# A change to a kernel

A Trainium2 kernel in raw Bass. Each change is traced through the code before it is run; then its result is given, and at the end why.

## The inputs

The reference program's inputs, by name, type and shape:

~~~text
x: float32 [6250, 32]
src: int32 [100000]
dst: int32 [100000]
edge_attr3_2x32: float32 [100000, 2, 32]
edge_attr_2: float32 [100000, 2]
edge_attr_3: float32 [100000, 3]
L0_gnn_W1a: float32 [32, 64]
L0_gnn_b1a: float32 [64]
L0_gnn_W2a: float32 [64, 64]
L0_gnn_b2a: float32 [64]
L0_gnn_W1b: float32 [64, 64]
L0_gnn_b1b: float32 [64]
L0_gnn_W2b: float32 [64, 32]
L0_gnn_b2b: float32 [32]
L1_gnn_W1: float32 [32, 32]
L1_gnn_b1: float32 [32]
L1_gnn_W2s: float32 [32, 64]
L1_gnn_b2s: float32 [64]
L1_gnn_W2d: float32 [32, 64]
L1_gnn_b2d: float32 [64]
L1_gnn_attn: float32 [1, 2, 32]
L2_gnn_weight: float32 [4, 4, 32, 32]
L3_gnn_stn1_w: float32 [125, 1, 64]
L3_gnn_stn1_b: float32 [64]
L3_gnn_stn2_w: float32 [125, 64, 64]
L3_gnn_stn2_b: float32 [64]
L3_gnn_stn3_w: float32 [64, 64]
L3_gnn_stn3_b: float32 [64]
L3_gnn_stn4_w: float32 [64, 3]
L3_gnn_stn4_b: float32 [3]
L3_gnn_conv_w: float32 [125, 32, 32]
L3_gnn_conv_b: float32 [32]
~~~

## The kernel

This version passes the check below. Parts that the changes do not touch are left out, as marked.

~~~python
from contextlib import ExitStack, contextmanager
import concourse.bass as bass
import concourse.mybir as mybir
import numpy as np
F32 = mybir.dt.float32
BF16 = mybir.dt.bfloat16
I32 = mybir.dt.int32
ALU = mybir.AluOpType
ACT = mybir.ActivationFunctionType
AX = mybir.AxisListType
N, E = 6250, 100000
D_IN, D_HID, HEADS = 32, 64, 2
K3 = 125
P = 128
# ... lines 15 to 17 left out
LO = 128
NB = -(-N // LO)
KEYS = NB + 1
NN = NB * LO
LAST = N - (NB - 1) * LO
T = 8
G = 104
QUADS = G // 4
# ... lines 26 to 29 left out
SLO, DLO, UV, UVW, SRC, DST, DPOS, HEAD = 0, 1, 2, 4, 7, 8, 9, 10
S_W = HEAD + D_HID
D_W = S_W + 3 * D_IN // 2
NODE = DLO
# ... lines 34 to 39 left out
    def sem(self, name):
        s = self.nc.alloc_semaphore(name=f"{name}_{self.nc.next_id()}")
        self.made.append(s)
        return s
    def sems(self, *names):
        return [self.sem(n) for n in names]
@contextmanager
def phase(nc):
    ph = Phase(nc)
    with ExitStack() as ctx:
        ph.ctx = ctx
# ... lines 51 to 55 left out
        self.eng, self.sem, self.n = eng, sem, 0
    def after(self, ins):
        ins.then_inc(self.sem, 1)
        self.n += 1
        self.eng.wait_ge(self.sem, self.n)
# ... lines 61 to 66 left out
    def again(self):
        self.eng.sem_clear(self.sem)
        self.n = 0
# ... lines 70 to 72 left out
        self.of = [ph.sems(f"{name}{b}a", f"{name}{b}b") for b in range(buffers)]
        self.seen = ph.sem("paced")
# ... lines 75 to 81 left out
    def wait(self, eng, b, groups):
        eng.wait_ge(self.of[b][0], groups * (16 * self.HALF))
        eng.sem_inc(self.seen, 1)
        eng.wait_ge(self.of[b][1], groups * (16 * self.HALF))
# ... lines 86 to 88 left out
        self.of = sb(k, ph, "spare", [LO, T, self.WIDTH])
        self.cleared, self.seen = ph.sems("cleared", "spared")
    def begin(self, pool):
        pool.sem_inc(self.cleared, T // 2)
    def again(self, pool, g, t):
        if t % (T // 2) == 0:
            pool.sem_inc(self.seen, 1)
            pool.wait_ge(self.cleared, g * (T // 2) + (t + T // 2) // 2)
            pool.sem_inc(self.seen, 1)
# ... lines 98 to 100 left out
def sb(k, ph, name, shape, dt=F32):
    ctx = ph.ctx if ph is not None else k.ctx
    return ctx.enter_context(k.nc.sbuf_tensor(f"{name}_{k.nc.next_id()}", shape, dt))
def pb(k, ph, name, shape, dt=F32):
    return ph.ctx.enter_context(k.nc.psum_tensor(f"{name}_{k.nc.next_id()}", shape, dt))
def dram(k, name, shape, dt=F32):
    return k.nc.dram_tensor(f"{name}_{k.nc.next_id()}", shape, dt).ap()
# ... lines 108 to 127 left out
def across(ap, n=128):
    return ap.unsqueeze(0).broadcast_to([n, ap.shape[0]])
def window(ap, offset, dims):
    return bass.AP(ap.tensor, ap.offset + offset, [list(ap.ap[0]), *[list(d) for d in dims]])
def last(ap, n):
    return ap.unsqueeze(len(ap.shape)).broadcast_to([*ap.shape, n])
def tiles(g):
    return bass.ds(g * T, T)
def load_blocks(k, eng, table, g):
    eng.reg_load(k.registers[eng.engine], table[0:1, bass.ds(g * T + LEAD, T)])
def block_of(k, eng, t):
    return eng.snap(k.registers[eng.engine][t], min_val=0, max_val=NB - 1)
def blocks_of(k, eng):
    return [block_of(k, eng, t) for t in range(T)]
def at_block(ap, v):
    return ap[:, bass.ds(v, 1), :].rearrange("p a f -> p (a f)")
# ... lines 144 to 148 left out
    def __init__(self, k, ph, rows=None):
        self.k = k
        self.rows = sb(k, ph, "rows", [LO, T, LO], BF16) if rows is None else rows
        self.of = pb(k, ph, "column16", [LO, LO, T], BF16)
# ... lines 153 to 164 left out
def one_hot(dve, out, column16, lo):
    return dve.tensor_tensor(out, column16, mid(lo, LO), ALU.is_equal)
def constants_phase(k, weights, x):
    nc = k.nc
    k.column = sb(k, None, "column", [LO, LO])
    k.column_less = sb(k, None, "column_less", [LO, 8])
    k.lane = sb(k, None, "lane", [LO, 1])
    k.eighth = sb(k, None, "eighth", [LO, 1])
    k.ident = sb(k, None, "ident", [LO, LO])
    k.ident16 = sb(k, None, "ident16", [LO, LO], BF16)
# ... lines 175 to 183 left out
        made, own, cleared, loaded = ph.sems("made", "own", "cleared", "loaded")
        with nc.Block() as block:
            @block.gpsimd
            def _(pool):
                nc.gpsimd.iota(col_i[:], pattern=[[1, LO]], base=0, channel_multiplier=0).then_inc(made, 1)
                nc.gpsimd.iota(lane_i[:], pattern=[[1, 1]], base=0, channel_multiplier=1).then_inc(made, 1)
                nc.gpsimd.iota(diff_i[:], pattern=[[1, LO]], base=0, channel_multiplier=-1).then_inc(made, 1)
# ... lines 191 to 225 left out
        self.of = stn2_w, conv_w, tent_w
# ... lines 227 to 234 left out
        stn2_w, conv_w, tent_w = self.of
# ... lines 236 to 251 left out
        now = bass.ds(i * self.step, self.step)
# ... lines 253 to 273 left out
    def one_hots(self, k, dve, g, b, column=None):
        column = k.column[:, 0:KEYS] if column is None else column
        at = self.key[:, bass.ds(g * T, T), :].rearrange("p t a -> p (t a)")
# ... lines 277 to 280 left out
def fill_rows(eng, rows, tile, sem, n, count=1):
    parts = rows.rearrange("(n p t) f -> n p (t f)", p=LO, t=FILL)[bass.ds(n, count)].rearrange("n p f -> p n f")
    of = tile[:].rearrange("p t f -> p (t f)")
# ... lines 284 to 293 left out
        loaded, own, drawn, filled, hot, counted, cleared, weighed = ph.sems(
            "loaded", "own", "drawn", "filled", "hot", "counted", "cleared", "weighed")
# ... lines 296 to 298 left out
            def _(sp):
                sp.wait_ge(cleared, 1)
                for n, of in enumerate((src, dst)):
                    edge_loads(sp, raw[n], of, 1, loaded)
                for to, of, width in ((uv_s, uv, 2), (uvw_s, uvw, 3)):
                    edge_loads(sp, to[:].rearrange("p t f -> p (t f)"), of.rearrange("e f -> (e f)"), width, loaded)
                sp.wait_ge(loaded, 128)
                k.table_w.load(sp, weighed)
                sp.wait_ge(weighed, 16 * TableWeights.LOADS)
            @block.scalar
            def _(act):
                act.wait_ge(drawn, 1)
                for n in range(FILLS):
                    fill_rows(act, s_rows, empty, filled, n)
                act.wait_ge(loaded, 128)
                nc.scalar.copy(s.head[:, :, UV:UVW], uv_s[:])
                nc.scalar.copy(s.head[:, :, UVW:SRC], uvw_s[:])
                act.wait_ge(filled, 16 * FILLS)
# ... lines 317 to 356 left out
    rows = G
# ... lines 358 to 364 left out
        numbered, own, ready, stored, loaded, cleared = ph.sems(
            "numbered", "own", "ready", "stored", "loaded", "cleared")
        with nc.Block() as block:
            @block.gpsimd
            def _(pool):
                nc.gpsimd.iota(tile_i[:], pattern=[[1, T]], base=0, channel_multiplier=T).then_inc(numbered, 1)
# ... lines 371 to 397 left out
            def _(sp):
                sp.wait_ge(ready, 1)
                for n in range(2):
                    sp.dma_start(lists[n].rearrange("(p t) -> p t", t=T), found_i[:, n, :]).then_inc(stored, 16)
                sp.wait_ge(stored, 32)
                sp.wait_ge(cleared, 2)
                for n, to in enumerate((k.of_src, k.of_dst)):
                    sp.dma_start(to[:, LEAD:LEAD + G * T], lists[n].unsqueeze(0)).then_inc(loaded, 16)
                sp.wait_ge(loaded, 32)
# ... lines 407 to 419 left out
        hot, ranked, own, placed, headed, seen, fetched, drawn, filled, split, stored = ph.sems(
            "hot", "ranked", "own", "placed", "headed", "seen", "fetched", "drawn", "filled", "split", "stored")
# ... lines 422 to 542 left out
    def __init__(self, k, ph, count=T, room=None):
# ... lines 544 to 546 left out
        part = lambda first, width: room[:, first * count:(first + width) * count]
# ... lines 548 to 552 left out
    def cell(self, dve, c, at):
        frac, rest = self.side[:, :, 1, :], self.side[:, :, 0, :]
        c.after(dve.tensor_scalar(frac, at, 4.0, None, ALU.mult))
        floor_clipped(dve, c, frac, self.whole[:], (self.q_i[:], self.q[:], self.over[:]), 3)
        c.after(dve.tensor_tensor(frac, frac, self.whole[:], ALU.subtract))
        c.after(dve.tensor_scalar(rest, frac, -1.0, 1.0, ALU.mult, ALU.add))
    def index(self, dve, c, node, index):
        whole, flat = self.whole, self.flat[:]
        c.after(dve.tensor_scalar(self.upper[:], whole[:, :, 2], 1.5, 73.0, ALU.is_gt, ALU.mult))
        c.after(dve.tensor_tensor(self.upper[:], self.upper[:], whole[:, :, 2], ALU.add))
        for scale, of, more in ((10.0, node, whole[:, :, 0]), (5.0, flat, whole[:, :, 1]), (3.0, flat, self.upper[:])):
            c.after(dve.scalar_tensor_tensor(flat, of, scale, more, ALU.mult, ALU.add))
        c.after(dve.tensor_copy(index, flat))
    def corners(self, dve, c, weights):
        side, count = self.side, self.count
        c.after(dve.tensor_tensor(self.pair[:], last(side[:, :, :, 1], 2),
                                  side[:, :, :, 2].unsqueeze(2).broadcast_to([LO, count, 2, 2]), ALU.mult))
        c.after(dve.tensor_tensor(weights.rearrange("p t (a b) -> p t a b", a=2), last(side[:, :, :, 0], 4),
                                  self.pair[:].rearrange("p t b d -> p t (b d)").unsqueeze(2).broadcast_to([LO, count, 2, 4]), ALU.mult))
# ... lines 572 to 576 left out
        self.pos, self.cell, self.q, self.over = (sb(k, ph, n, [LO, count, 2]) for n in ("pos", "cell", "q", "over"))
        self.q_i = sb(k, ph, "q_i", [LO, count, 2], I32)
        self.tent = sb(k, ph, "tent", [LO, count, 2, 2])
        self.flat = sb(k, ph, "flat", [LO, count])
    def cells(self, dve, c, uv, node, index):
        q, over, cell, flat = self.q[:], self.over[:], self.cell[:], self.flat[:]
# ... lines 583 to 595 left out
    def corners(self, dve, c, weights):
        c.after(dve.tensor_tensor(weights.rearrange("p t (a b) -> p t a b", a=2), last(self.tent[:, :, :, 0], 2),
                                  self.tent[:, :, :, 1].unsqueeze(2).broadcast_to([LO, self.count, 2, 2]), ALU.mult))
def zeros(k):
    return mid(k.zero16[:], 4)
def clear_sums(k, acc_p, banks):
    for n in range(banks):
        m = k.nc.tensor.matmul(acc_p[:, n, :], k.zero16[:], zeros(k), start=True, stop=False)
    return m
# ... lines 605 to 611 left out
        row = [sb(k, ph, "row", [LO, T, D_W]) for _ in range(4)]
        hot16 = [sb(k, ph, "hot16", [LO, LO, T], BF16) for _ in range(2)]
        hot_s = [sb(k, ph, "hot_s", [LO, T, LO]) for _ in range(2)]
        turned_s = sb(k, ph, "turned_s", [LO, T, LO], BF16)
# ... lines 616 to 621 left out
        turned_p = pb(k, ph, "turned_p", [LO, T, LO], BF16)
        feat_p = pb(k, ph, "feat_p", [LO, T, LO])
        sum_p = [pb(k, ph, f"sum_p{b}", [LO, 2, 512]) for b in range(2)]
        hot, based, own, turned, copied, widened, picked, joined, summed, ready, seen = ph.sems(
            "hot", "based", "own", "turned", "copied", "widened", "picked", "joined", "summed", "ready", "seen")
        loaded = [ph.sem(f"loaded{b}") for b in range(4)]
# ... lines 628 to 633 left out
            def _(sp):
                with sp.Fori(0, QUADS) as i:
                    for b in range(4):
                        g = i * 4 + b
                        scattered.wait(sp, b, i)
                        sp.sem_inc(ready, 1)
                        sp.wait_ge(based, i * 4 + b)
                        sp.sem_inc(ready, 1)
                        sp.dma_start(row[b][:, :, 0:S_W], group(s_rows, g)).then_inc(loaded[b], 16)
# ... lines 643 to 742 left out
        row = [sb(k, ph, "row", [LO, T, D_W]) for _ in range(4)]
        hot_d = [sb(k, ph, "hot_d", [LO, LO, T], BF16) for _ in range(2)]
        acc_p = pb(k, ph, "acc_p", [LO, 7, 512])
        acc = acc_p[:].rearrange("p a (h f) -> p (a h) f", f=2 * D_IN)
        lo_now = [sb(k, ph, "lo_now", [LO, T], BF16) for _ in range(2)]
        column16 = columns(k, ph)
        hot, kept, summed, ready, seen, own = ph.sems("hot", "kept", "summed", "ready", "seen", "own")
        loaded = [ph.sem(f"loaded{b}") for b in range(4)]
        with nc.Block() as block:
            @block.sync
            def _(sp):
                with sp.Fori(0, QUADS) as i:
                    for b in range(4):
                        sp.wait_ge(summed, i * 4 + (b + 1))
                        sp.sem_inc(ready, 1)
                        sp.wait_ge(kept, i * 8 + (2 * b + 2))
                        sp.sem_inc(ready, 1)
                        sp.dma_start(row[b][:], group(d_rows, i * 4 + b)).then_inc(loaded[b], 16)
# ... lines 761 to 775 left out
            def _(act):
                act.sem_inc(kept, 8)
                with act.Fori(0, QUADS) as i:
                    for b in range(4):
                        act.wait_ge(loaded[b], i * 16 + 16)
                        act.sem_inc(seen, 1)
                        to = tiles(i * 4 + b)
                        nc.scalar.copy(k.lo_d[:, to], row[b][:, :, DLO]).then_inc(kept, 1)
                        nc.scalar.copy(k.src_d[:, to], row[b][:].bitcast(I32)[:, :, SRC]).then_inc(kept, 1)
# ... lines 785 to 807 left out
        self.bias = sb(k, ph, "bias", [onwards * self.C, 1] if across_nodes else [LO, self.C]) if self.biases else None
# ... lines 809 to 819 left out
        for of in self.biases:
# ... lines 821 to 828 left out
def dense_phase(k, src, K, layers, finish, behind=None, shelf=None):
    nc = k.nc
    S = len(layers) - 1
# ... lines 832 to 852 left out
        turned, back, taken, own, cleared, weighed, ready = ph.sems("turned", "back", "taken", "own", "cleared", "weighed", "ready")
        shelved, stored, storing = ph.sems("shelved", "stored", "storing")
        copied = [ph.sem(f"copied{s}") for s in range(S + 1)]
        made = [ph.sem(f"made{s}") for s in range(S)]
        lowered = [ph.sem(f"lowered{s}") for s in range(S)]
        exped = [ph.sem(f"exped{s}") for s in range(S)]
# ... lines 859 to 997 left out
        to = dest[:, first:first + count, :]
# ... lines 999 to 1003 left out
        now, over = slice(first, first + count), rest[:, 0:count, :]
        part = lambda n: to[:, now, n * C:(n + 1) * C]
# ... lines 1006 to 1013 left out
        to = dest[:, first:first + count, :]
# ... lines 1015 to 1019 left out
        to = dest[:, first:first + count, :]
# ... lines 1021 to 1026 left out
        own = ph.sem("own")
        with nc.Block() as block:
            @block.vector
            def _(dve):
                body(dve, Chain(dve, own), ph)
# ... lines 1032 to 1040 left out
        own, ready, rooted = ph.sems("own", "ready", "rooted")
# ... lines 1042 to 1056 left out
            def _(act):
                act.wait_ge(ready, 1)
                nc.scalar.activation(root[:], var[:], ACT.Sqrt).then_inc(rooted, 1)
def elu_phase(k, v, C, bias=None, degree=None):
# ... lines 1061 to 1063 left out
        own, ready, exped = ph.sems("own", "ready", "exped")
        with nc.Block() as block:
            @block.vector
            def _(dve):
                c = Chain(dve, own)
                mean_and_bias(dve, c, v, C, bias, degree, d)
                dve.tensor_scalar(low[:], v[:], 0.0, None, ALU.min).then_inc(ready, 1)
                dve.wait_ge(exped, 1)
                c.after(dve.tensor_scalar(v[:], v[:], 0.0, -1.0, ALU.max, ALU.add))
                dve.tensor_tensor(v[:], v[:], low[:], ALU.add)
            @block.scalar
            def _(act):
                act.wait_ge(ready, 1)
                nc.scalar.activation(low[:], low[:], ACT.Exp).then_inc(exped, 1)
# ... lines 1078 to 1086 left out
    def __init__(self, k, ph, src, K, weights, C, rows, side, wide, piece, table, tail=None, shared=False, banks=5, zs=2):
        self.k, self.src, self.K, self.C, self.rows, self.side = k, src, K, C, rows, side
        self.wide, self.step, self.tail, self.piece = wide, wide - 1, tail, piece
        self.cells = (side - 1) // self.step
# ... lines 1091 to 1105 left out
        self.now = [sb(k, ph, "now", [LO, 3, self.copies, K], BF16) for _ in range(2)]
        self.rest = [sb(k, ph, "rest", [LO, K]) for _ in range(2)]
        self.turned = [sb(k, ph, "turned", [LO, len(self.stacks), LO], BF16) for _ in range(2)]
        self.z = [sb(k, ph, "z", [LO, min(rows, piece * most) * self.cells * self.unit]) for _ in range(zs)]
        self.turned_p = pb(k, ph, "turned_p", [LO, 8, LO], BF16)
        self.made_p = [pb(k, ph, f"made_p{n}", [LO, 512]) for n in range(self.banks)]
        self.taken, self.seen, self.flipped, self.copied, self.made, self.weighed = ph.sems(
            "taken", "seen", "flipped", "copied", "made", "weighed")
        self.ready, self.waited, self.asked = ph.sems("ready", "waited", "asked")
# ... lines 1115 to 1119 left out
        for to, of in zip(self.weights, self.weights_of):
# ... lines 1121 to 1127 left out
        cells, unit = self.cells, self.unit
        to = self.flat[:, bass.ds(g, 1), :].rearrange("p a (c r u) -> p (a c) r u", c=cells, r=self.rows)
# ... lines 1130 to 1219 left out
            def _(sp):
                table.sync(sp)
                table.finish(sp)
# ... lines 1223 to 1242 left out
            def _(act):
                table.begin_copies(act)
                with act.Fori(0, NB // 2) as i:
                    for b in range(2):
                        table.scalar(act, i * 2 + b, b, i)
                table.scalar(act, NB - 1, 0, NB // 2, more=False)
# ... lines 1249 to 1258 left out
class PairTable:
    PAIRS, PARTS = NB // 2, 25
    STEPS = 2 * PARTS
    BANKS, ZS, PIECE = 4, 4, 5
# ... lines 1263 to 1363 left out
class Convolution:
    WIDE, SPAN, CELLS = 3, 20, 2
# ... lines 1366 to 1373 left out
class Indices:
# ... lines 1375 to 1381 left out
    def put_part(self, dve, of, part, b):
        dve.sem_inc(self.seen, 1)
        dve.tensor_copy(self.now[b][:], of[:, part * T:part * T + T]).then_inc(self.ready, 1)
# ... lines 1385 to 1402 left out
def second_sum_phase(k, table, dest, making):
    nc = k.nc
    with phase(nc) as ph:
        column16 = columns(k, ph)
        got = [sb(k, ph, "got", [LO, T, 3 * D_HID], BF16) for _ in range(4)]
        hot_d = [sb(k, ph, "hot_d", [LO, LO, T], BF16) for _ in range(2)]
        sum_p = [pb(k, ph, f"sum_p{b}", [LO, T, D_HID]) for b in range(2)]
        hot, summed, own, seen = ph.sems("hot", "summed", "own", "seen")
        gathered = Landings(ph, "gathered", 4)
        indices = Indices(k, ph, k.src_d)
        other = PairTable(k, ph, *making)
        spare = Spare(k, ph)
        with nc.Block() as block:
            @block.gpsimd
            def _(pool):
                spare.begin(pool)
                with pool.Fori(0, QUADS) as i:
                    for b in range(4):
                        pool.wait_ge(indices.ready, i * 4 + (b + 1))
                        pool.sem_inc(seen, 1)
                        gather(pool, got, table, indices, i, b, gathered, spare=spare)
            @block.vector
            def _(dve):
# ... lines 1426 to 1430 left out
                def group_of(i, b):
                    g, b2 = i * 4 + b, b % 2
                    one_hot(dve, hot_d[b2][:], column16[:], k.lo_d[:, tiles(g)]).then_inc(hot, 1)
                    load_blocks(k, dve, k.of_dst, g - 1)
                    now = blocks_of(k, dve)
                    dve.wait_ge(summed, g + 1)
# ... lines 1437 to 1451 left out
                dve.wait_ge(summed, G + 1)
# ... lines 1453 to 1456 left out
            def sums(pe, i, b):
                g, b2 = i * 4 + b, b % 2
                pe.wait_ge(hot, g + 1)
                gathered.wait(pe, b, i + 1)
# ... lines 1461 to 1464 left out
                m.then_inc(summed, 1)
            @block.sync
            def _(sp):
                other.sync(sp)
            @block.tensor
            def _(pe):
                nc.tensor.matmul(sum_p[1][:].rearrange("p t f -> p (t f)"), k.zero16[:], zeros(k),
                                 start=True, stop=True).then_inc(summed, 1)
# ... lines 1473 to 1475 left out
                with pe.Fori(0, other.PAIRS) as i:
                    for b in range(4):
# ... lines 1478 to 1480 left out
                        sums(pe, i, b)
                other.multiply(pe, other.PAIRS, range(other.PARTS), 1)
                for i in range(other.PAIRS, QUADS):
                    for b in range(4):
                        sums(pe, i, b)
            @block.scalar
            def _(act):
                other.scalar(act)
# ... lines 1489 to 1509 stand in the diff
        held_p = pb(k, ph, "held_p", [LO, 512])
# ... lines 1511 to 1521 stand in the diff
                with pool.Fori(0, QUADS) as i:
# ... lines 1523 to 1528 stand in the diff
                c = Chain(dve, own)
                column.begin(dve)
                cells(dve, c, 0)
# ... lines 1532 to 1599 stand in the diff
        self.C = C
    def corner(self, g, a, b, d, n):
        C, span = self.C, Convolution.SPAN
        return window(g[:], (a * 15 + b * 3 + d) * C, [(span * C, T), (C, n), (1, C)])
    PART = T // 2
    def some(self, g, part, at, dims):
        span = Convolution.SPAN
        return window(g[:], (part * self.PART * span + at) * self.C, dims)
    def part(self, dve, c, at, weights, msg, part):
        C, tile = self.C, (Convolution.SPAN * self.C, self.PART)
        now = slice(part * self.PART, (part + 1) * self.PART)
        for n in range(4):
            v = self.some(at, part, n // 2 * 15 + n % 2 * 3, [tile, (C, 2), (1, C)])
            m = dve.tensor_tensor(v, v, last(weights[:, now, 2 * n:2 * n + 2], C), ALU.mult)
        c.after(m)
        for a in range(2):
            to = self.some(at, part, a * 15, [tile, (3 * C, 2), (1, C)])
            m = dve.tensor_tensor(to, to, self.some(at, part, a * 15 + 1, [tile, (3 * C, 2), (1, C)]), ALU.add)
# ... lines 1618 to 1627 left out
def spline_phase(k, conv, dest):
    nc = k.nc
    C = conv.C
    with phase(nc) as ph:
        got = [sb(k, ph, "got", [LO, T, conv.SPAN * C]) for _ in range(4)]
        msg = [sb(k, ph, "msg", [LO, T, C]) for _ in range(4)]
        hot_s = [sb(k, ph, "hot_s", [LO, T, LO]) for _ in range(4)]
        hot16 = [sb(k, ph, "hot16", [LO, LO, T], BF16) for _ in range(4)]
        acc_p = pb(k, ph, "acc_p", [LO, 4, 512])
        acc = acc_p[:].rearrange("p a (h f) -> p (a h) f", f=C)
# ... lines 1638 to 1640 left out
        column = PsumColumns(k, ph, prod[:].bitcast(BF16)[:, :, 0:2, :].rearrange("p t c f -> p t (c f)"))
        hot, based, weighed, widened, summed, own, seen = ph.sems("hot", "based", "weighed", "widened", "summed", "own", "seen")
        gathered = Landings(ph, "gathered", 4)
        indices = Indices(k, ph, k.spline_i, 4)
        corners = Corners(C)
        spare = Spare(k, ph)
        with nc.Block() as block:
            @block.gpsimd
            def _(pool):
                spare.begin(pool)
                with pool.Fori(0, QUADS) as i:
                    for b in range(4):
                        pool.wait_ge(indices.ready, i * 4 + (b + 1))
                        pool.sem_inc(seen, 1)
                        if b == 0:
                            pool.wait_ge(summed, i * 4 + 2)
# ... lines 1657 to 1659 left out
            def _(dve):
# ... lines 1661 to 1664 left out
                dve.sem_inc(based, 2)
                with dve.Fori(0, QUADS) as i:
                    c.again()
                    for b in range(4):
                        g, b2 = i * 4 + b, b % 2
                        gathered.wait(dve, b, i + 1)
# ... lines 1671 to 1680 left out
            def _(act):
                with act.Fori(0, QUADS) as i:
                    for b in range(4):
                        g = i * 4 + b
                        act.wait_ge(based, g + 1)
                        nc.scalar.copy(weight[b % 2], k.spline_w[:, tiles(g), :]).then_inc(weighed, 1)
                        act.wait_ge(hot, g + 1)
                        nc.scalar.copy(hot_s[b][:], hot16[b][:].rearrange("p l t -> p t l")).then_inc(widened, 1)
            @block.tensor
            def _(pe):
                column.turn(pe)
                clear_sums(k, acc_p, 4).then_inc(summed, 6)
                with pe.Fori(0, QUADS) as i:
                    for b in range(4):
                        g = i * 4 + b
                        load_blocks(k, pe, k.of_src, g)
                        now = blocks_of(k, pe)
# ... lines 1698 to 1716 left out
def score_phase(k, table, feat, d_rows, a):
    nc = k.nc
    H = T * HEADS
    with phase(nc) as ph:
# ... lines 1721 to 1758 left out
        with nc.Block() as block:
            @block.sync
            def _(sp):
                with sp.Fori(0, QUADS) as i:
                    for b in range(4):
                        sp.wait_ge(stored[b], i * 32)
                        sp.sem_inc(fetched, 1)
                        sp.dma_start(prod[b][:], group(d_rows, i * 4 + b)[:, :, HEAD:S_W]).then_inc(loaded[b], 16)
            @block.gpsimd
            def _(pool):
                nc.gpsimd.iota(row_i[:], pattern=[[1, 1]], base=0, channel_multiplier=1).then_inc(prepared, 1)
                spare.begin(pool)
                with pool.Fori(0, QUADS) as i:
                    for b in range(4):
                        pool.wait_ge(indices.ready, i * 4 + (b + 1))
                        pool.sem_inc(seen, 1)
                        gather(pool, got, table, indices, i, b, gathered, spare=spare)
# ... lines 1776 to 1850 left out
            def base(pe, g):
                load_blocks(k, pe, k.of_dst, g)
                now = blocks_of(k, pe)
# ... lines 1854 to 1878 left out
            def _(pe):
# ... lines 1880 to 1882 left out
                nc.tensor.matmul(top_p[:], k.zero16[:], zeros(k), start=True, stop=True).then_inc(summed, 1)
                pe.sem_inc(started, 1)
                pe.wait_ge(summed, 1)
# ... lines 1886 to 1890 left out
                with pe.Fori(0, G // 8) as i:
                    for b in range(8):
# ... lines 1893 to 1895 left out
                        nc.tensor.transpose(e_p[:, 0:LO], e16[:].rearrange("p s h -> p (s h)"), k.ident16[:]).then_inc(e_turned, 1)
# ... lines 1897 to 1910 left out
            def copies(act, b, g, count):
                act.wait_ge(turned, g + 1)
                act.wait_ge(stored[b], count)
                act.sem_inc(seen, 1)
                nc.scalar.copy(turned16[b][:], turned_p[:]).then_inc(copied, 1)
                nc.scalar.copy(turned_s[:], turned_p[:]).then_inc(copied, 1)
            def exps_of(act, g, b):
                act.wait_ge(lessened, g + 1)
                nc.scalar.activation(a.exps[:, tiles(g), :], z[:], ACT.Exp)
                nc.scalar.activation(top_exp[b % 2][:, 1], z[:], ACT.Exp).then_inc(exped, 1)
            def keep_maxima(act, g, b):
                act.wait_ge(maxed, g + 1)
                act.sem_inc(seen, 1)
                nc.scalar.copy(a.tops[:, tiles(g), :], top_exp[b % 2][:, 0]).then_inc(kept, 1)
            @block.scalar
            def _(act):
                act.sem_inc(kept, 1)
                for g in range(2):
                    act.wait_ge(turned, g + 1)
                    nc.scalar.copy(turned16[g][:], turned_p[:]).then_inc(copied, 1)
                    nc.scalar.copy(turned_s[:], turned_p[:]).then_inc(copied, 1)
                with act.Fori(0, QUADS) as i:
                    for b in range(4):
                        g = i * 4 + b
                        act.wait_ge(e_turned, g + 1)
                        nc.scalar.copy(e_t[:], e_p[:, 0:LO]).then_inc(e_copied, 1)
# ... lines 1937 to 1942 left out
                        act.dma_start(group(a.turned, g), turned16[b][:]).then_inc(stored[b], 16)
# ... lines 1944 to 1946 left out
                for b in range(4):
                    act.wait_ge(stored[b], QUADS * 32)
def factors_phase(k, lists, a):
    nc = k.nc
    M = G * T
    with phase(nc) as ph:
        block_i, block_f = sb(k, ph, "block_i", [LO, M], I32), sb(k, ph, "block_f", [LO, M + 2])
# ... lines 1954 to 1960 stand in the diff
            return window(x, (M - 1) * HEADS + h if backwards else h, [(-HEADS if backwards else HEADS, M)])
        with nc.Block() as block:
            @block.sync
            def _(sp):
                sp.dma_start(block_i[:], across(lists[1])).then_inc(loaded, 16)
            @block.vector
            def _(dve):
                c = Chain(dve, own)
                tops, sums = groups_late(a.tops, "tops"), groups_late(a.sums, "sums")
                dve.memset(block_f[:, 0:1], -1.0)
                dve.memset(block_f[:, M + 1:], -1.0)
                dve.wait_ge(loaded, 16)
# ... lines 1973 to 1982 left out
                c.after(dve.tensor_tensor(less[:], tops, less[:], ALU.subtract))
                dve.sem_inc(ready, 1)
                dve.wait_ge(exped, 1)
                c.after(dve.tensor_tensor(part[:], less[:], sums, ALU.mult))
# ... lines 1987 to 1992 left out
                c.after(dve.tensor_tensor(down[:], down[:], part[:], ALU.subtract))
                c.after(dve.tensor_tensor(part[:], up[:], down[:], ALU.add))
                c.after(dve.tensor_scalar(part[:], part[:], 1e-9, None, ALU.max))
                c.after(dve.reciprocal(part[:], part[:]))
                c.after(dve.tensor_tensor(part[:], part[:], less[:], ALU.mult))
# ... lines 1998 to 2005 stand in the diff
    with phase(nc) as ph:
        prod = [sb(k, ph, "prod", [LO, T, D_HID]) for _ in range(4)]
        turned16 = [sb(k, ph, "turned16", [LO, T, LO], BF16) for _ in range(2)]
        hot_d = [sb(k, ph, "hot_d", [LO, T, LO]) for _ in range(2)]
# ... lines 2010 to 2013 left out
        factor_p = [pb(k, ph, f"factor_p{b}", [LO, 512]) for b in range(2)]
        acc_p = pb(k, ph, "acc_p", [LO, 4, 512])
        acc = acc_p[:].rearrange("p a (h f) -> p (a h) f", f=D_IN)
        picked, weighed, exped, based_d, summed_d, hot_made, own, fetched, seen = ph.sems(
            "picked", "weighed", "exped", "based_d", "summed_d", "hot_made", "own", "fetched", "seen")
        loaded = [ph.sem(f"loaded{b}") for b in range(4)]
        turned = [ph.sem(f"turned{b}") for b in range(2)]
        per_head = lambda x: x[:].rearrange("p t (h f) -> p (t h) f", h=HEADS)
        got = [sb(k, ph, "got", [LO, T, conv.SPAN * C]) for _ in range(2)]
        hot_s = [sb(k, ph, "hot_s", [LO, T, LO]) for _ in range(2)]
# ... lines 2024 to 2026 left out
        hot, based_s, summed_s, asked, stepped = ph.sems("hot", "based_s", "summed_s", "asked", "stepped")
        asked_p, fetched_a = ph.sems("asked_p", "fetched_a")
        gathered = Landings(ph, "gathered", 2)
        indices = Indices(k, ph, None, 2)
        spline, corners = Spline(k, ph, 4 * T, k.src_d[:].bitcast(F32)), Corners(C)
        weight, index = sb(k, ph, "weight", [LO, 4 * T, 8]), sb(k, ph, "index", [LO, 4 * T], I32)
        def cells(dve, c, i):
            head = k.head_s[:, bass.ds(i * (4 * T), 4 * T), :]
            spline.cell(dve, c, head[:, :, UVW:SRC])
            spline.index(dve, c, head[:, :, NODE], index[:])
        with nc.Block() as block:
            @block.sync
            def _(sp):
                with sp.Fori(0, QUADS) as i:
                    for b in range(4):
                        g, b2 = i * 4 + b, b % 2
                        sp.wait_ge(picked, g + 1)
                        sp.sem_inc(fetched, 1)
                        sp.dma_start(turned16[b2][:], group(a.turned, g)).then_inc(turned[b2], 16)
                        sp.wait_ge(based_d, g + 1)
                        sp.sem_inc(fetched, 1)
                        sp.dma_start(prod[b][:], group(a.prods, g)).then_inc(loaded[b], 16)
            @block.gpsimd
            def _(pool):
                with pool.Fori(0, G // 2) as i:
                    for b in range(2):
                        def half(n):
                            pool.wait_ge(indices.ready, i * 4 + (2 * b + n + 1))
                            pool.sem_inc(asked, 1)
                        gather(pool, got, conv.table, indices, i, b, gathered, half)
            @block.tensor
            def _(pe):
                clear_sums(k, acc_p, 4).then_inc(summed_d, 1)
                pe.sem_inc(picked, 2)
                nc.tensor.matmul(sum_p[1][:].rearrange("p t f -> p (t f)"), k.zero16[:], zeros(k),
                                 start=True, stop=True).then_inc(summed_s, 1)
                def sums(g, b2):
                    load_blocks(k, pe, k.of_dst, g)
                    now = blocks_of(k, pe)
# ... lines 2066 to 2091 left out
            def _(dve):
                c = Chain(dve, own)
                def sums_and_softmax(g, b):
                    ex, b2 = prod[b % 4], b % 2
                    load_blocks(k, dve, k.of_src, g)
                    now = blocks_of(k, dve)
# ... lines 2098 to 2111 left out
                    made = c.step(dve.tensor_tensor(per_head(ex), per_head(ex), last(total[:], D_IN), ALU.mult))
# ... lines 2113 to 2156 left out
            def _(act):
# ... lines 2158 to 2175 left out
                with act.Fori(0, QUADS) as i:
                    steps.again()
                    for b in range(4):
# ... lines 2179 to 2183 left out
                        at = per_head(prod[b])
                        for n in range(H):
                            m = nc.scalar.activation(at[:, n, :], at[:, n, :], ACT.Exp, bias=below[b2][:, n:n + 1],
                                                     scale=alpha[b2][:, n:n + 1])
# ... lines 2188 to 2198 left out
def gin_layers(k, s_rows, d_rows, making):
    nc, w, n, xs = k.nc, k.w, k.dense_w, k.xs
    with layer(k):
        b = sb(k, None, "b", [LO, NB, D_HID])
        with layer(k):
# ... lines 2204 to 2206 left out
            with layer(k):
                h16 = sb(k, None, "h16", [LO, NB, LO], BF16)
                sums = sb(k, None, "sums", [LO, NB, K3 + 1])
# ... lines 2210 to 2255 left out
def last_layers(k, conv, t32):
    w, xs = k.w, k.xs
    with layer(k):
        y = sb(k, None, "y", [LO, NB, D_IN])
        with layer(k):
# ... lines 2261 to 2264 left out
            t16 = sb(k, None, "t16", [LO, NB, D_IN], BF16)
# ... lines 2266 to 2276 left out
def program(nc, x, src, dst, edge_attr3_2x32, edge_attr_2, edge_attr_3, W1a, b1a, W2a, b2a, W1b, b1b, W2b, b2b,
# ... lines 2278 to 2282 left out
    with ExitStack() as ctx:
        k.ctx = ctx
        weights = {
            "attn": across(attn.rearrange("a h f -> (a h f)")), "stn1_b": across(stn1_b), "stn2_b": across(stn2_b),
            "conv_b": across(conv_b),
# ... lines 2288 to 2295 left out
        k.table_w = TableWeights(k, stn2_w, conv_w, tent_w)
        k.of_src, k.of_dst = (sb(k, None, n, [1, LEAD + G * T + T], I32) for n in ("of_src", "of_dst"))
        lists = [dram(k, "blocks", [G * T], I32) for _ in range(2)]
        s_rows, d_rows = dram(k, "s_rows", [SLOTS, S_W]), dram(k, "d_rows", [SLOTS, D_W])
        with layer(k):
            s = Sorter(k)
            load_phase(k, s, src, dst, edge_attr_2, edge_attr_3, s_rows)
            starts_phase(k, s, lists)
            place_phase(k, s, edge_attr3_2x32.rearrange("e h f -> (e h f)"), s_rows, d_rows)
# ... lines 2305 to 2310 stand in the diff
        def clear(dve, c, ph):
            dve.memset(k.head_s[:, G * T:, :], 0.0)
            dve.memset(k.lo_d[:, G * T:], -1.0)
            dve.memset(k.lo_s[:, G * T:], -1.0)
            dve.memset(k.src_d[:, G * T:], 0)
# ... lines 2316 to 2325 left out
        k.spline_w = sb(k, None, "spline_w", [LO, G * T, 8])
        k.spline_i = sb(k, None, "spline_i", [LO, (G + AHEAD + 1) * T], I32)
# ... lines 2328 to 2335 left out
                def _(sp):
                    full = (NB - 1) * LO
                    sp.dma_start(out[0:full].rearrange("(j p) f -> p j f", p=LO), k.xs[:, 0:NB - 1, :]).then_inc(stored, 16)
                    sp.dma_start(out[full:N], k.xs[0:LAST, NB - 1, :]).then_inc(stored, 16)
                    sp.wait_ge(stored, 32)
# ... lines 2341 to 2360 left out
~~~

## The check

Each version is built for the chip and then run in the instruction-level simulator with its race detector on. The run must end, and the outputs must be finite and agree with the reference within bounds. A version can fail by a data race, a semaphore race, a deadlock, NaN or inf, wrong values, a read of memory that it has not written, or a refusal by the build. The simulator fills memory that was never written with NaN and refuses most reads of bytes that still belong to an earlier tile.

## Change 1, to the kernel above

~~~diff
--- before.py
+++ after.py
@@ -1489,21 +1489,23 @@
 def tent_phase(k, table, t16, dest):
     nc = k.nc
     W = 2 * D_IN + 4
+    RING, NINE = 8, 9
     with phase(nc) as ph:
         got = [sb(k, ph, "got", [LO, T, 2 * W]) for _ in range(4)]
-        msg = [sb(k, ph, "msg", [LO, T, D_IN]) for _ in range(2)]
-        hot16 = [sb(k, ph, "hot16", [LO, LO, T], BF16) for _ in range(2)]
-        hot_s = [sb(k, ph, "hot_s", [LO, T, LO]) for _ in range(2)]
-        turned_s = sb(k, ph, "turned_s", [LO, T, LO], BF16)
-        here, there = sb(k, ph, "here", [LO, T, 3]), sb(k, ph, "there", [LO, T, 3])
+        msg = [sb(k, ph, "msg", [LO, T, D_IN]) for _ in range(4)]
+        hot16 = [sb(k, ph, "hot16", [LO, LO, T], BF16) for _ in range(4)]
+        hot_s = [sb(k, ph, "hot_s", [LO, T, LO]) for _ in range(4)]
+        row = [sb(k, ph, "row", [LO, LO * T], BF16) for _ in range(4)]
+        crossed_s = [sb(k, ph, "crossed_s", [LO, LO, T], BF16) for _ in range(RING)]
+        here, there = sb(k, ph, "here", [LO, 4 * T, 3]), sb(k, ph, "there", [LO, T, 3])
         uvw = sb(k, ph, "uvw", [LO, T, 3])
         spline = Spline(k, ph)
-        turned_p = pb(k, ph, "turned_p", [LO, T, LO], BF16)
-        here_p = pb(k, ph, "here_p", [LO, T, 64])
+        here_p = [pb(k, ph, f"here_p{n}", [LO, 512]) for n in range(2)]
         acc_p = pb(k, ph, "acc_p", [LO, 4, 512])
         acc = acc_p[:].rearrange("p a (h f) -> p (a h) f", f=D_IN)
-        hot, based, turned, copied, widened, picked, summed, own, seen = ph.sems(
-            "hot", "based", "turned", "copied", "widened", "picked", "summed", "own", "seen")
+        hot, based, crossed, widened, picked, taken, summed, own, stepped, seen = ph.sems(
+            "hot", "based", "crossed", "widened", "picked", "taken", "summed", "own", "stepped", "seen")
+        loaded = [ph.sem(f"loaded{b}") for b in range(4)]
         gathered = Landings(ph, "gathered", 4)
         indices = Indices(k, ph, None)
         tent = Tent(k, ph, 4 * T)
@@ -1511,11 +1513,21 @@
         tent_w = held_p[:, 0:16 * T].rearrange("p (t x) -> p t x", x=4)
         column = PsumColumns(k, ph)
         tent_i = sb(k, ph, "tent_i", [LO, 4 * T], I32)
+        rows = k.lo_rows.rearrange("(g x) -> g x", g=G)
+        LAPS = G // RING - 1
         def cells(dve, c, i):
             head = k.head_s[:, bass.ds(i * (4 * T), 4 * T), :]
             tent.cells(dve, c, head[:, :, UV:UVW], head[:, :, NODE], tent_i[:])
         spare = Spare(k, ph)
         with nc.Block() as block:
+            @block.sync
+            def _(sp):
+                with sp.Fori(0, QUADS) as i:
+                    for b in range(4):
+                        g = i * 4 + b
+                        sp.wait_ge(crossed, g + 1)
+                        sp.sem_inc(seen, 1)
+                        sp.dma_start(row[b][:], across(rows[bass.ds(g, 1)].rearrange("a x -> (a x)"))).then_inc(loaded[b], 16)
             @block.gpsimd
             def _(pool):
                 spare.begin(pool)
@@ -1523,6 +1535,9 @@
                     for b in range(4):
                         pool.wait_ge(indices.ready, i * 4 + (b + 1))
                         pool.sem_inc(seen, 1)
+                        if b == 0:
+                            pool.wait_ge(summed, i * 4 + 2)
+                            pool.sem_inc(seen, 1)
                         gather(pool, got, table, indices, i, b, gathered, spare=spare)
             @block.vector
             def _(dve):
@@ -1532,68 +1547,104 @@
                 tent.corners(dve, c, tent_w)
                 for b in range(3):
                     indices.put_part(dve, tent_i, b, b)
-                with dve.Fori(0, QUADS) as i:
+                dve.sem_inc(taken, 2)
+                def group_of(g, quad, b8):
+                    b = b8 % 4
+                    indices.put_part(dve, tent_i, (b + 3) % 4, (b + 3) % 4)
+                    if b == 0:
+                        cells(dve, c, quad + 1)
+                        dve.wait_ge(picked, quad + 3)
+                        of = here_p[b8 // 4][:, 0:4 * T * NINE].rearrange("p (t s f) -> p t f s", s=3, f=3)
+                        c.after(dve.tensor_reduce(here[:], of, AX.X, ALU.add))
+                        dve.sem_inc(taken, 1)
+                    dve.wait_ge(summed, g + 3)
+                    one_hot(dve, hot16[b][:], column.of[:], k.lo_s[:, tiles(g)]).then_inc(hot, 1)
+                    gathered.wait(dve, b, quad + 1)
+                    v = got[b][:].rearrange("p t (c f) -> p t c f", c=2)
+                    dve.tensor_copy(there[:], v[:, :, 0, 2 * D_IN:2 * D_IN + 3])
+                    for n in range(2):
+                        part = v[:, :, n, 0:2 * D_IN].rearrange("p t (d f) -> p t d f", d=2)
+                        m = dve.tensor_tensor(part, part, last(tent_w[:, b * T:b * T + T, 2 * n:2 * n + 2], D_IN), ALU.mult)
+                    c.after(m)
+                    c.after(dve.tensor_tensor(v[:, :, 0, 0:2 * D_IN], v[:, :, 0, 0:2 * D_IN], v[:, :, 1, 0:2 * D_IN], ALU.add))
+                    dve.tensor_tensor(msg[b][:], v[:, :, 0, 0:D_IN], v[:, :, 0, D_IN:2 * D_IN], ALU.add).then_inc(based, 1)
+                    if b == 3:
+                        tent.corners(dve, c, tent_w)
+                    c.after(dve.tensor_tensor(uvw[:], k.head_s[:, tiles(g), UVW:SRC], there[:], ALU.add))
+                    c.after(dve.tensor_tensor(uvw[:], uvw[:], here[:, b * T:(b + 1) * T, :], ALU.subtract))
+                    c.after(dve.tensor_scalar(uvw[:], uvw[:], 0.0, 1.0, ALU.max, ALU.min))
+                    spline.cell(dve, c, uvw[:])
+                    spline.index(dve, c, k.head_s[:, tiles(g), NODE], k.spline_i[:, tiles(g)])
+                    spline.corners(dve, c, k.spline_w[:, tiles(g), :])
+                with dve.Fori(0, LAPS) as i:
                     c.again()
-                    for b in range(4):
-                        g, b2 = i * 4 + b, b % 2
-                        indices.put_part(dve, tent_i, (b + 3) % 4, (b + 3) % 4)
-                        if b == 0:
-                            cells(dve, c, i + 1)
-                        dve.wait_ge(summed, g)
-                        one_hot(dve, hot16[b2][:], column.of[:], k.lo_s[:, tiles(g)]).then_inc(hot, 1)
-                        gathered.wait(dve, b, i + 1)
-                        v = got[b][:].rearrange("p t (c f) -> p t c f", c=2)
-                        dve.tensor_copy(there[:], v[:, :, 0, 2 * D_IN:2 * D_IN + 3])
-                        for n in range(2):
-                            part = v[:, :, n, 0:2 * D_IN].rearrange("p t (d f) -> p t d f", d=2)
-                            m = dve.tensor_tensor(part, part, last(tent_w[:, b * T:b * T + T, 2 * n:2 * n + 2], D_IN), ALU.mult)
-                        c.after(m)
-                        c.after(dve.tensor_tensor(v[:, :, 0, 0:2 * D_IN], v[:, :, 0, 0:2 * D_IN], v[:, :, 1, 0:2 * D_IN], ALU.add))
-                        dve.tensor_tensor(msg[b2][:], v[:, :, 0, 0:D_IN], v[:, :, 0, D_IN:2 * D_IN], ALU.add).then_inc(based, 1)
-                        if b == 3:
-                            tent.corners(dve, c, tent_w)
-                        dve.wait_ge(picked, g + 1)
-                        c.after(dve.tensor_tensor(uvw[:], k.head_s[:, tiles(g), UVW:SRC], there[:], ALU.add))
-                        c.after(dve.tensor_reduce(here[:], here_p[:, :, 0:9].rearrange("p t (s f) -> p t f s", s=3), AX.X, ALU.add))
-                        c.after(dve.tensor_tensor(uvw[:], uvw[:], here[:], ALU.subtract))
-                        c.after(dve.tensor_scalar(uvw[:], uvw[:], 0.0, 1.0, ALU.max, ALU.min))
-                        spline.cell(dve, c, uvw[:])
-                        spline.index(dve, c, k.head_s[:, tiles(g), NODE], k.spline_i[:, tiles(g)])
-                        spline.corners(dve, c, k.spline_w[:, tiles(g), :])
-                dve.wait_ge(summed, G + 2)
+                    for b in range(RING):
+                        group_of(i * RING + b, i * 2 + b // 4, b)
+                for b in range(RING):
+                    group_of(LAPS * RING + b, LAPS * 2 + b // 4, b)
+                dve.wait_ge(summed, G + 7)
                 dve.tensor_copy(dest[:], acc[:, 0:NB, :])
             @block.scalar
             def _(act):
-                with act.Fori(0, G // 2) as i:
-                    for b in range(2):
-                        act.wait_ge(turned, i * 2 + (b + 1))
-                        nc.scalar.copy(turned_s[:], turned_p[:]).then_inc(copied, 1)
-                        nc.scalar.copy(hot_s[b][:], hot16[b][:].rearrange("p l t -> p t l")).then_inc(widened, 1)
+                def cross(g, quad, b8):
+                    to, b = crossed_s[b8][:].rearrange("p l t -> p (l t)"), b8 % 4
+                    act.wait_ge(loaded[b], quad * 16 + 16)
+                    act.sem_inc(seen, 1)
+                    act.wait_ge(picked, quad + 1)
+                    act.sem_inc(seen, 1)
+                    m = nc.scalar.activation(to, row[b][:], ACT.Abs, bias=k.lane[:], scale=-1.0)
+                    steps.after(m)
+                    nc.scalar.activation(to, to, ACT.Relu, bias=1.0, scale=-1.0).then_inc(crossed, 1)
+                def group_of(g, b8):
+                    act.wait_ge(hot, g + 1)
+                    nc.scalar.copy(hot_s[b8 % 4][:], hot16[b8 % 4][:].rearrange("p l t -> p t l")).then_inc(widened, 1)
+                steps = Chain(act, stepped)
+                act.sem_inc(crossed, 4)
+                for g in range(RING):
+                    cross(g, g // 4, g)
+                with act.Fori(0, LAPS) as i:
+                    steps.again()
+                    for b in range(RING):
+                        group_of(i * RING + b, b)
+                        cross(i * RING + (b + RING), i * 2 + 2 + b // 4, b)
+                for b in range(RING):
+                    group_of(LAPS * RING + b, b)
             @block.tensor
             def _(pe):
+                def pick(quad, n):
+                    pe.wait_ge(crossed, quad * 4 + 8)
+                    pe.wait_ge(taken, quad + 1)
+                    for b in range(4):
+                        load_blocks(k, pe, k.of_src, quad * 4 + b)
+                        now = blocks_of(k, pe)
+                        for t in range(T):
+                            at = (b * T + t) * NINE
+                            m = nc.tensor.matmul(here_p[n][:, at:at + NINE], crossed_s[n * 4 + b][:, :, t],
+                                                 t16[:, bass.ds(now[t], 1), 0:NINE].rearrange("p a f -> p (a f)"),
+                                                 start=True, stop=True)
+                    m.then_inc(picked, 1)
+                def sums(g, b):
+                    load_blocks(k, pe, k.of_src, g)
+                    now = blocks_of(k, pe)
+                    pe.wait_ge(widened, g + 1)
+                    pe.wait_ge(based, g + 1)
+                    for t in range(T):
+                        m = nc.tensor.matmul(at_block(acc, now[t]), hot_s[b][:, t, :], msg[b][:, t, :],
+                                             start=False, stop=False)
+                    m.then_inc(summed, 1)
                 column.turn(pe)
-                clear_sums(k, acc_p, 4).then_inc(summed, 1)
-                with pe.Fori(0, QUADS) as i:
-                    for b in range(4):
-                        g, b2 = i * 4 + b, b % 2
-                        pe.wait_ge(hot, g + 1)
-                        pe.wait_ge(copied, g)
-                        for t in range(T):
-                            m = nc.tensor.transpose(turned_p[:, t, :], hot16[b2][:, :, t], k.ident16[:])
-                        m.then_inc(turned, 1)
-                        load_blocks(k, pe, k.of_src, g)
-                        now = blocks_of(k, pe)
-                        pe.wait_ge(copied, g + 1)
-                        for t in range(T):
-                            m = nc.tensor.matmul(here_p[:, t, 0:D_IN], turned_s[:, t, :], at_block(t16, now[t]),
-                                                 start=True, stop=True)
-                        m.then_inc(picked, 1)
-                        pe.wait_ge(widened, g + 1)
-                        pe.wait_ge(based, g + 1)
-                        for t in range(T):
-                            m = nc.tensor.matmul(at_block(acc, now[t]), hot_s[b2][:, t, :], msg[b2][:, t, :],
-                                                 start=False, stop=False)
-                        m.then_inc(summed, 1)
+                clear_sums(k, acc_p, 4).then_inc(summed, 6)
+                pe.sem_inc(picked, 2)
+                pick(0, 0)
+                with pe.Fori(0, LAPS) as i:
+                    for b in range(RING):
+                        if b % 4 == 0:
+                            pick(i * 2 + (b // 4 + 1), (b // 4 + 1) % 2)
+                        sums(i * RING + b, b % 4)
+                for b in range(RING):
+                    if b == 0:
+                        pick(LAPS * 2 + 1, 1)
+                    sums(LAPS * RING + b, b % 4)
                 close_sums(k, acc_p, 4).then_inc(summed, 1)
 class Corners:
     def __init__(self, C):
@@ -1954,7 +2005,7 @@
         same, apart = sb(k, ph, "same", [LO, M + 1]), sb(k, ph, "apart", [LO, M + 1])
         up, down, less, part = (sb(k, ph, n, [LO, M, HEADS]) for n in ("up", "down", "less", "part"))
         splits = Splits(k, ph, [LO, M, HEADS])
-        loaded, own, ready, exped = ph.sems("loaded", "own", "ready", "exped")
+        loaded, own, ready, exped, filed = ph.sems("loaded", "own", "ready", "exped", "filed")
         def back(x):
             return window(x, M - 1, [(-1, M)])
         def head(x, h, backwards=False):
@@ -1998,8 +2049,11 @@
                 splits.put(dve, c, part[:], lambda n: a.factor16[:, 0:M, n, :])
             @block.scalar
             def _(act):
+                act.dma_start(k.lo_rows.rearrange("(g p t) -> p g t", p=LO, t=T),
+                              k.lo_s[:, 0:G * T].rearrange("p (g t) -> p g t", t=T)).then_inc(filed, 16)
                 act.wait_ge(ready, 1)
                 nc.scalar.activation(less[:], less[:], ACT.Exp).then_inc(exped, 1)
+                act.wait_ge(filed, 16)
 def message_phase(k, a, dest, conv, shift):
     nc = k.nc
     H, C = T * HEADS, conv.C
@@ -2305,6 +2359,7 @@
         k.head_s = sb(k, None, "head_s", [LO, (G + 4) * T, 7])
         k.lo_d = sb(k, None, "lo_d", [LO, (G + 2) * T], BF16)
         k.lo_s = sb(k, None, "lo_s", [LO, (G + 2) * T], BF16)
+        k.lo_rows = dram(k, "lo_rows", [G * LO * T], BF16)
         k.src_d = sb(k, None, "src_d", [LO, (G + AHEAD) * T], I32)
         k.degree = sb(k, None, "degree", [LO, NB])
         t32 = sb(k, None, "t32", [LO, NB, 4])
~~~

### Trace

1. Hunks in order.
- `tent_phase` buffers: `msg`, `hot16`, `hot_s` go from 2 to 4; new `row` (4 of [128, 1024] bf16) and `crossed_s` (8); `here` widens to 32 tiles; `turned_s`, `turned_p` go; `here_p` becomes two banks; new semaphores `crossed`, `taken`, `stepped`, `loaded[0..3]`.
- `rows` views `k.lo_rows`; `LAPS` = 104 // 8 − 1 = 12; new sync block loads `row[b]`.
- Pool gains `wait_ge(summed, i * 4 + 2)` at b == 0.
- Vector, scalar and tensor blocks rewritten in laps of 8 groups plus an unrolled tail.
- `factors_phase`: semaphore `filed`, DMA of `k.lo_s` into `k.lo_rows`.
- `program`: DRAM tensor `lo_rows`.

2. Space. PSUM: `here_p` 2, `acc_p` 4, `held_p` 1, `column.of` [128, 128, 8] bf16 = 2 KiB, 1 bank: 8 of 8, as before (`turned_p` 1 and `here_p` 1 replaced). SBUF growth per partition: `msg` +2 KiB, `hot16` +4, `hot_s` +8, `row` +8, `crossed_s` +16, `turned_s` −2: about 36 KiB. The resident total cannot be formed from the printed lines.

3. Who writes `lo_rows` first? Scalar stores it in `factors_phase` and closes with `act.wait_ge(filed, 16)`. `tent_phase` writes `k.spline_i` and `k.spline_w`, allocated after the `clear` lines; the call order of the phases is left out. The store has runs of 8 elements: 128 × 104 = 13,312 runs over 16 engines, 832 each, far below the 65,535 limit in the Trainium skill, "DMA: Bandwidth & Descriptors". Layout (g p t) makes `row[b][q, p*8+t]` = `lo_s[p, g*8+t]` on each partition q.

4. Values. `Abs(lane − lo)` then `Relu(1 − x)` gives 1 where `lo` = q, else 0; integers up to 128 are exact in bf16, and `lo` = −1 gives 0. `crossed_s[..][:, :, t]` is [q, p], the transposed one-hot that `turned_s[:, t, :]` held. `here_p[n]` takes 32 × 9 = 288 columns of 512; the view "(t s f) -> t f s" reads exactly those, matching `at = (b * T + t) * NINE`. Only columns 0:9 were read before as well. Each matmul is its own group, so cleared bits leave earlier data intact.

5. `row[b]` ring. `crossed` starts at 4; cross g lifts it to g + 5. Sync waits `crossed >= g + 1`: g = 0..3 pass on the prefill, g = 4 needs 5, the Relu of cross 0, which follows the Abs that read `row[0]` through `steps.after(m)`. Scalar waits `loaded[b] >= quad * 16 + 16`; the next load into that slot cannot start before this cross ends, so one DMA is in flight per semaphore. Last: cross 103, quad 11·2 + 2 + 1 = 25, wait 416 = 26 × 16.

6. `crossed_s` ring. `picked` starts at 2; pick q lifts it to q + 3. Cross of quad q waits `picked >= quad + 1`: quad 2 needs 3, pick 0, the last reader of slots 0..3. Pick q waits `crossed >= quad * 4 + 8`, the cross of group 4q + 3; quad 25 needs 108 = 4 + 104. Slot `n * 4 + b` with n = quad % 2 equals g % 8 in loop and tail (pick 25, n = 1).

7. `here_p` banks. Vector waits `picked >= quad + 3` before the reduce of `here_p[b8 // 4]`. `taken` starts at 2 and rises after `c.after(reduce)`; pick q waits `taken >= q + 1`, so pick 2 waits for reduce 0 of bank 0. TensorE writes the other bank meanwhile. The reduce overwriting `here` follows the chained subtract of the previous quad.

8. `summed`. Prefill 6; sums g lifts it to g + 7. Vector waits `g + 3`, sums g − 4, the last reader of `hot_s[b]` and `msg[b]`; that sum waited `widened`, so the copy out of `hot16[b]` is finished too. Scalar's write of `hot_s[b]` follows `hot >= g + 1`, which carries the same order. Final: 6 + 104 + 1 = 111 = G + 7. The prefill comes after `column.turn(pe)` in matmul order, so g = 0 still waits for `column.of`. Pool's wait `i * 4 + 2` is met by the jump 0 → 6 at i = 0 and 1, then by sums 4i − 5; the passing spline phase prints the same pair, and the value is reached by one engine's ordered increments. No cycle through this wait: it needs only sums 4i − 5, which needs vector group 4i − 5.

9. Deadlock? TensorE: pick 0, pick 1, sums 0..3, pick 2. Pick 1 needs crosses 0..7, all in scalar's prologue, needing `picked >= 2` only. Pick 2 needs cross 11, issued after `group_of(3)`, needing `hot >= 4` (vector group 3 needs `summed >= 6`) and `picked >= 3`. Middle: pick q needs cross 4q + 3, after `hot` of group 4q − 5, which needs sums 4q − 9, already issued. Vector at quad q needs pick q, issued before sums of quad q − 1. The chain always points backward.

10. Chain clears. `steps.again()` clears `stepped` after eight prologue increments, each waited by `after`. The tail of scalar uses no steps. Vector's tail has no `c.again()`: the Python count `c.n` left by tracing the body equals the semaphore value after the last lap, each lap starting from a clear, so counting continues correctly.

11. Neighbours on one engine. Scalar: the Abs into `crossed_s[b8]` overwrites an earlier Relu output, ordered through `crossed` → pick → `picked`. Vector: `dve.tensor_copy(there[:], ...)` is covered by the later `c.after(m)`. The removed `wait_ge(picked, g + 1)` stood before the `uvw` add and guarded only `here_p`. In vector, the reduce and `sem_inc(taken)` stand between the wait on `picked` and the next one on `summed`, so these two are separated. In `pick`, two waits stand back to back, followed by `reg_load`; the Trainium skill does not say how a build handles that. Unsignalled waits on `crossed`, `taken` and `picked` are each on a counter raised by one engine's ordered increments, so each value has one meaning.

12. Bounds. `cells(dve, c, 26)` reads `head_s` tiles 832..863, inside (G + 4)·T = 864. `load_blocks` in `pick` reaches group 103 at most. Register reload between picks with matmuls queued depends on `snap`.

13. Weighing. No printed line gives a fault on any schedule. The riskiest new access is the TensorE overwrite of `here_p[n]` against the vector reduce, closed by `pe.wait_ge(taken, quad + 1)`. Open risks: SBUF growth of 36 KiB, register pressure from five loads per lap half, and the unseen phase order for `lo_rows`. The forecast is a pass.

Verdict before the run: it passes the check (chance of passing: 66 in 100).

### Result

The version passed the check. It also gave the right result on a Trainium2 chip.

## Why change 1 passed

A near version failed with a data race:

~~~text
PsumBankConflict: PSUM bank conflict (core 0): DVE READ(here_p_14190) and the earlier PE WRITE(here_p_14190) both use PSUM bank 0, partitions 0-31, and nothing orders them: the earlier instruction is PE instruction #20402 and engine DVE is only synchronized with PE instructions through #20378.
Prior Instruction I-16452 :  PE Matmult out=[dt.float32@here_p_14190_set+447:[[1024, 128], [1, 9]]] in=[dt.bfloat16@t16_14114_set:R[PE_tmp_16450][[1568, 128], [1, 9]], dt.bfloat16@crossed_s_14181_set+7:[[1024, 128], [8, 128]]] start_tensor_calc=True stop_tensor_calc=True tile_size=(128, 128) tile_position=(0, 0)  update:S[picked_14196]++1
[cut]
~~~

From that version to this one (the hunks that bear on the fault; 3 others are left out):

~~~diff
--- before.py
+++ after.py
@@ -1498,8 +1498,8 @@
         row = [sb(k, ph, "row", [LO, LO * T], BF16) for _ in range(4)]
         crossed_s = [sb(k, ph, "crossed_s", [LO, LO, T], BF16) for _ in range(RING)]
-        here, there = sb(k, ph, "here", [LO, T, 3]), sb(k, ph, "there", [LO, T, 3])
+        here, there = sb(k, ph, "here", [LO, 4 * T, 3]), sb(k, ph, "there", [LO, T, 3])
         uvw = sb(k, ph, "uvw", [LO, T, 3])
         spline = Spline(k, ph)
-        here_p = pb(k, ph, "here_p", [LO, RING, LO])
+        here_p = [pb(k, ph, f"here_p{n}", [LO, 512]) for n in range(2)]
         acc_p = pb(k, ph, "acc_p", [LO, 4, 512])
         acc = acc_p[:].rearrange("p a (h f) -> p (a h) f", f=D_IN)
@@ -1548,5 +1548,5 @@
                 for b in range(3):
                     indices.put_part(dve, tent_i, b, b)
-                dve.sem_inc(taken, RING)
+                dve.sem_inc(taken, 2)
                 def group_of(g, quad, b8):
                     b = b8 % 4
@@ -1554,4 +1554,8 @@
                     if b == 0:
                         cells(dve, c, quad + 1)
+                        dve.wait_ge(picked, quad + 3)
+                        of = here_p[b8 // 4][:, 0:4 * T * NINE].rearrange("p (t s f) -> p t f s", s=3, f=3)
+                        c.after(dve.tensor_reduce(here[:], of, AX.X, ALU.add))
+                        dve.sem_inc(taken, 1)
                     dve.wait_ge(summed, g + 3)
                     one_hot(dve, hot16[b][:], column.of[:], k.lo_s[:, tiles(g)]).then_inc(hot, 1)
@@ -1567,10 +1571,6 @@
                     if b == 3:
                         tent.corners(dve, c, tent_w)
-                    dve.wait_ge(picked, g + (RING + 1))
                     c.after(dve.tensor_tensor(uvw[:], k.head_s[:, tiles(g), UVW:SRC], there[:], ALU.add))
-                    of = here_p[:, b8, 0:T * NINE].rearrange("p (t s f) -> p t f s", t=T, s=3)
-                    c.after(dve.tensor_reduce(here[:], of, AX.X, ALU.add))
-                    dve.sem_inc(taken, 1)
-                    c.after(dve.tensor_tensor(uvw[:], uvw[:], here[:], ALU.subtract))
+                    c.after(dve.tensor_tensor(uvw[:], uvw[:], here[:, b * T:(b + 1) * T, :], ALU.subtract))
                     c.after(dve.tensor_scalar(uvw[:], uvw[:], 0.0, 1.0, ALU.max, ALU.min))
                     spline.cell(dve, c, uvw[:])
@@ -1607,20 +1607,20 @@
                     for b in range(RING):
                         group_of(i * RING + b, b)
-                        cross(i * RING + (b + EARLY), i * 2 + (b + EARLY) // 4, (b + EARLY) % RING)
+                        cross(i * RING + (b + RING), i * 2 + 2 + b // 4, b)
                 for b in range(RING):
-                    g = LAPS * RING + b
-                    group_of(g, b)
-                    if g + EARLY < G:
-                        cross(g + EARLY, (g + EARLY) // 4, (b + EARLY) % RING)
+                    group_of(LAPS * RING + b, b)
             @block.tensor
             def _(pe):
-                def pick(g, b8):
-                    load_blocks(k, pe, k.of_src, g)
-                    now = blocks_of(k, pe)
-                    pe.wait_ge(crossed, g + 5)
-                    pe.wait_ge(taken, g + 1)
-                    for t in range(T):
-                        m = nc.tensor.matmul(here_p[:, b8, t * NINE:(t + 1) * NINE], crossed_s[b8][:, :, t],
-                                             t16[:, bass.ds(now[t], 1), 0:NINE].rearrange("p a f -> p (a f)"), start=True, stop=True)
+                def pick(quad, n):
+                    pe.wait_ge(crossed, quad * 4 + 8)
+                    pe.wait_ge(taken, quad + 1)
+                    for b in range(4):
+                        load_blocks(k, pe, k.of_src, quad * 4 + b)
+                        now = blocks_of(k, pe)
+                        for t in range(T):
+                            at = (b * T + t) * NINE
+                            m = nc.tensor.matmul(here_p[n][:, at:at + NINE], crossed_s[n * 4 + b][:, :, t],
+                                                 t16[:, bass.ds(now[t], 1), 0:NINE].rearrange("p a f -> p (a f)"),
+                                                 start=True, stop=True)
                     m.then_inc(picked, 1)
                 def sums(g, b):
@@ -1635,16 +1635,15 @@
                 column.turn(pe)
                 clear_sums(k, acc_p, 4).then_inc(summed, 6)
-                pe.sem_inc(picked, RING)
-                for g in range(EARLY):
-                    pick(g, g)
+                pe.sem_inc(picked, 2)
+                pick(0, 0)
                 with pe.Fori(0, LAPS) as i:
                     for b in range(RING):
-                        pick(i * RING + (b + EARLY), (b + EARLY) % RING)
+                        if b % 4 == 0:
+                            pick(i * 2 + (b // 4 + 1), (b // 4 + 1) % 2)
                         sums(i * RING + b, b % 4)
                 for b in range(RING):
-                    g = LAPS * RING + b
-                    if g + EARLY < G:
-                        pick(g + EARLY, (b + EARLY) % RING)
-                    sums(g, b % 4)
+                    if b == 0:
+                        pick(LAPS * 2 + 1, 1)
+                    sums(LAPS * RING + b, b % 4)
                 close_sums(k, acc_p, 4).then_inc(summed, 1)
 class Corners:
~~~

The riskiest place is `here_p`, where TensorE runs ahead of the vector engine. The deciding rule is in the Trainium skill, "PSUM — Partial Sum Buffer": two engines on one bank × quadrant collide even at disjoint columns, so PSUM is guarded by bank. The message applies the same rule.

In the near version `here_p` was one [128, 8, 128] fp32 tensor, with four slots of 128 columns per bank, guarded per slot by `dve.wait_ge(picked, g + (RING + 1))`. At g = 0 the wait for 9 covers pick 0 only. The message's write starts at element 447 = 3 × 128 + 7 × 9, the last matmul of slot 3, also in bank 0. The reduce is the vector engine's only printed read of `here_p`, and its wait covers the pick of its own slot, so the read is the reduce of an earlier slot of bank 0. On the chip the skill page gives a collision error and wrong reads (not run).

This version gives each quad a whole bank, `here_p = [pb(k, ph, f"here_p{n}", [LO, 512]) for n in range(2)]`. One increment, `m.then_inc(picked, 1)`, follows all 32 matmuls, which complete in order. `dve.wait_ge(picked, quad + 3)` holds the reduce until then, and `pe.wait_ge(taken, quad + 1)` keeps pick q out of that bank until reduce q − 2 is done.

The trace in hindsight. Step 7 decided it: one bank per quad, `picked >= quad + 3` before the reduce, `taken >= quad + 1` before the overwrite. Step 13 named that access as the riskiest. The counts in steps 2, 3, 5, 6, 8 and 12 recount correctly (8 banks, 36 KiB, 832, 416, 108, 111, 864).

Step 13's "five loads per lap half" is false: four `load_blocks` in `pick` plus four in `sums` make eight.

Steps 2, 3 and 10 rested on left-out lines, step 12 on `snap`, and step 11 left the back-to-back waits open. The pass settles SBUF space, registers, the phase order for `lo_rows` and those waits.

To carry over. When TensorE is made to run ahead of a PSUM reader through a ring of slots, map each slot to its 2 KiB bank. Check that the reader's wait covers every write into that bank, and that the writer's wait covers the last read of it, not only of the slot.
